# A change to a kernel

A Trainium2 kernel in raw Bass. Each change is traced through the code before it is run; then its result is given, and at the end why.

## The inputs

The reference program's inputs, by name, type and shape:

~~~text
x: float32 [625, 768]
src: int32 [10000]
dst: int32 [10000]
edge_type_4: int32 [10000]
L0_gnn_W1: float32 [4, 768, 768]
L0_gnn_root1: float32 [768, 768]
L0_gnn_b1: float32 [768]
L0_gnn_W2: float32 [4, 768, 768]
L0_gnn_root2: float32 [768, 768]
L0_gnn_b2: float32 [768]
L0_gnn_W3: float32 [4, 768, 768]
L0_gnn_root3: float32 [768, 768]
L0_gnn_b3: float32 [768]
L1_gnn_W1: float32 [768, 768]
L1_gnn_b1: float32 [768]
L1_gnn_W2: float32 [768, 768]
L1_gnn_b2: float32 [768]
L2_gnn_W1: float32 [768, 1024]
L2_gnn_a_src1: float32 [4, 256]
L2_gnn_a_dst1: float32 [4, 256]
L2_gnn_b1: float32 [1024]
L2_gnn_g1: float32 [1024]
L2_gnn_be1: float32 [1024]
L2_gnn_Wr1: float32 [768, 1024]
L2_gnn_br1: float32 [1024]
L2_gnn_W2: float32 [1024, 768]
L2_gnn_a_src2: float32 [1, 768]
L2_gnn_a_dst2: float32 [1, 768]
L2_gnn_b2: float32 [768]
L2_gnn_g2: float32 [768]
L2_gnn_be2: float32 [768]
L2_gnn_Wr2: float32 [1024, 768]
L2_gnn_br2: float32 [768]
L3_gnn_W1: float32 [768, 768]
L3_gnn_a_src1: float32 [8, 96]
L3_gnn_a_dst1: float32 [8, 96]
L3_gnn_b1: float32 [768]
L3_gnn_W2: float32 [768, 768]
L3_gnn_a_src2: float32 [1, 768]
L3_gnn_a_dst2: float32 [1, 768]
L3_gnn_b2: float32 [768]
~~~

## The kernel

This version passes the check below. Parts that the changes do not touch are left out, as marked.

~~~python
from contextlib import ExitStack
import concourse.bass as bass
from concourse import mybir
F32 = mybir.dt.float32
F32R = mybir.dt.float32r
BF16 = mybir.dt.bfloat16
FP16 = mybir.dt.float16
I32 = mybir.dt.int32
I16 = mybir.dt.int16
ALU = mybir.AluOpType
ACT = mybir.ActivationFunctionType
AX = mybir.AxisListType
N = 625
D = 768
E = 10000
BP = 125
NB = N // BP
KC = D // 128
# ... lines 19 to 34 left out
HID = 1024
HEADS2, C2 = 4, 256
HEADS3, C3 = 8, 96
# ... lines 38 to 45 left out
PIECES = [(0, 384), (384, 384)]
K8 = HID // 128
# ... lines 48 to 56 left out
WPITCH = HW + 2 * HEADS3
BASE_L1 = RLAYERS * L0_CHUNKS
BASE_L2 = BASE_L1 + 2 * gemm_chunks(KC, PIECES)
BASE_L2B = BASE_L2 + 2 * gemm_chunks(KC, PIECES1)
BASE_L3 = BASE_L2B + 2 * gemm_chunks(K8, PIECES)
NCHUNKS = BASE_L3 + 2 * gemm_chunks(KC, PIECES)
# ... lines 63 to 65 left out
class Attention:
    def __init__(self, before, heads, c, k, pieces, residual, chunk, loops, events, kept):
# ... lines 68 to 84 left out
        self.head0 = g.head0 + g.heads if g else 0
# ... lines 86 to 88 left out
        if residual:
            first = list(range(NB)) if g is None else [2, 0, 1, 3, 4]
# ... lines 91 to 113 left out
    def parts_of_tile(self, j):
        return self.part0 + max(i for i, p in enumerate(self.parts) if p[1] == j) + 1
    def parts_of_turn(self, v):
        return self.part0 + max(i for i, p in enumerate(self.parts) if p[0] == v) + 1
    def blocks_of_turn(self, v):
        return self.tile0 * NB + min(4 * (v + 1), len(self.tiles) * NB)
    def turns_within(self, tiles):
        return self.turns if tiles == len(self.tiles) else tiles * NB // 4
    def pair_bank(self, h):
        return 5 if self.residual else 4 if self.by_head else 2
# ... lines 124 to 134 stand in the diff
A_ROWS = (("L2_gnn_a_src1", "L2_gnn_a_dst1"), ("L2_gnn_a_src2", "L2_gnn_a_dst2"),
          ("L3_gnn_a_src1", "L3_gnn_a_dst1"), ("L3_gnn_a_src2", "L3_gnn_a_dst2"))
PRE_RING = 4
def score_chunks():
    return [(i, p, k) for i, q in enumerate(LAYERS) for p in range(len(q.pieces)) for k in range(q.k)]
def score_slots():
    halves = [(1, 0, i) for i in range(H_UNITS)] + [(1, 1, i) for i in range(2 * NB, H_UNITS)]
    halves += [(2, 0, i) for i in range(1, H_UNITS)]
    chunks, table = list(range(len(PRE))), {}
# ... lines 144 to 151 left out
class Memory:
    def __init__(self, nc):
# ... lines 154 to 164 left out
        ah = xn + D * NB * 4
# ... lines 166 to 168 left out
        bias = h + 6208
        tail = bias + 9216
# ... lines 171 to 177 left out
        self.xn = at("x_nat", [128, NB, D], F32, xn)
# ... lines 179 to 185 left out
        self.bias0 = at("rgcn_bias", [128, RLAYERS, D], F32, bias)
# ... lines 187 to 238 left out
        self.before = at("strictly_before", [128, BP], BF16, tail + 3072)
# ... lines 240 to 256 left out
        self.xres = at("x_residual", [128, NB, D], F32, ah)
# ... lines 258 to 274 left out
        self.elu = at("elu_exp", [128, 2, NB, C3], F32, ah + 56416 + 8 * 4 * N)
# ... lines 276 to 278 left out
        self.par = [at("par0", [128, HID], F32, h), at("par1", [128, HID], F32, tail),
                    None, at("par3", [128, HID], F32, x + 40000)]
# ... lines 281 to 309 left out
def program(nc, x, src, dst, etype, weights, rgcn_bias, gcn_bias, vec, out):
    ctx = ExitStack()
    with ctx:
        nc.disable_value_cache = True
        mem = Memory(nc)
        ps = ctx.enter_context(nc.psum_tensor("psum", [128, 8 * 512], F32))
        def sem(name):
            return ctx.enter_context(nc.semaphore(name))
# ... lines 318 to 370 left out
        xT_lo_ready = sem("xT_lo_ready")
# ... lines 372 to 384 left out
        res_biased = sem("res_biased")
# ... lines 386 to 393 left out
        UNITS = 2 * NB
        T_L1 = UNITS * (1 + RLAYERS)
# ... lines 396 to 455 left out
                    out.append(("root",) + roots.pop(0))
            return out
        plan = adjacency_plan()
        block = ctx.enter_context(nc.Block())
        gemm_done = sem("gemm_done")
        gemm_read = sem("gemm_read")
        params_loaded = sem("params_loaded")
        b2_loaded = sem("b2_loaded")
        pre_loaded = [sem(f"pre_loaded{i}") for i in range(PRE_RING)]
        pre_rows_loaded = [sem(f"pre_rows_loaded{i}") for i in range(2)]
        pre_used = sem("pre_used")
        pre_sums = sem("pre_sums")
        sums_moved = sem("sums_moved")
        wa_ready = sem("wa_ready")
        al_split = sem("al_split")
        al_copied = sem("al_copied")
# ... lines 472 to 476 left out
        cols_ready = sem("cols_ready")
# ... lines 478 to 493 left out
        rows_added = sem("rows_added")
        bias_added = sem("bias_added")
        mask_done = sem("mask_done")
        mask_read = sem("mask_read")
# ... lines 498 to 504 stand in the diff
        last_biased = sem("last_biased")
        last_ready = sem("last_ready")
        T_Q = [T_L1 + (1 + i) * UNITS for i in range(4)]
        def score_pieces(off, width=N):
# ... lines 509 to 526 left out
        def made_by_vector(q, h, k):
            return scored(q, h, k) - LATE * (h if q is Q2 else HEADS3 if q is Q3 else 0)
        def made_late(h, k):
            return LATE * h + k - (NB - LATE) + 1
# ... lines 531 to 545 left out
        def bias_strip(h):
            return mem.par[1][0:BP, h * C3:(h + 1) * C3].rearrange("p (a c) -> p a c", a=1).to_broadcast([BP, NB, C3])
        def strip(h):
            return mem.resid[0:BP, :, h * C3:(h + 1) * C3]
        def unit_bank(q, u):
            a, width = q.units[u]
            return bank(q.out_bank(u), 0, width)
        def dest0(b):
            return mem.dest0[b % 2][0:BP, :]
        X8_BANKS = [4, 3] * 3 + [5, 6, 7, 4]
        EXPS_AHEAD = [(), range(NB), (), range(2)]
# ... lines 557 to 563 stand in the diff
            return mem.br1[0][0:BP, a:a + width] if a < HW else mem.br1[1][0:BP, a - HW:a - HW + width]
        def feat(q, m, h0=0, h1=None):
            v = mem.feat[0:BP, 0:NB * q.heads * q.w].rearrange("p (m h w) -> p m h w", m=NB, h=q.heads)
            return v[:, m, h0:q.heads if h1 is None else h1, 0:q.c]
        def feat_flat(q, m, a, e):
# ... lines 569 to 593 left out
        def _(sp):
            for i, v in enumerate((src, dst, etype)):
                sp.dma_start(mem.edges_i[0:BP, i, :], v.rearrange("(p t) -> p t", t=ET)).then_inc(edges_loaded, 16)
            sp.dma_start(mem.xn[0:BP, :, :], x.rearrange("(m p) d -> p m d", p=BP)).then_inc(x_loaded, 16)
            sp.dma_start(mem.bias0[0:BP, :, :].rearrange("p l d -> p (l d)"),
                         rgcn_bias.rearrange("(a l) d -> a (l d)", a=1).to_broadcast([BP, RLAYERS * D])
# ... lines 600 to 611 left out
            for m in range(NB):
                sp.dma_start(mem.xres[0:BP, m, :], x.rearrange("(m p) d -> p m d", p=BP)[:, m, :]).then_inc(res_loaded, 16)
# ... lines 614 to 619 left out
            sp.dma_start(mem.bias1[0:BP, :, :].rearrange("p l d -> p (l d)"),
                         gcn_bias.rearrange("(a l) d -> a (l d)", a=1).to_broadcast([BP, 2 * D])
# ... lines 622 to 628 left out
            for m in range(NB - 1):
                sp.wait_ge(normed[5], m + 1)
                sp.dma_start(o[:, m, :], mem.xres[0:BP, m, :]).then_inc(stored, 16)
            sp.wait_ge(half_normed, 1)
            sp.dma_start(o[:, NB - 1, HW:D], mem.xres[0:BP, NB - 1, HW:D]).then_inc(stored, 16)
            sp.wait_ge(stored, 16 * (NB + 1))
        @block.gpsimd
        def _(pool):
# ... lines 637 to 742 left out
            def q0_gain(b):
                pool.wait_ge(normed[2], b + 1)
                nc.gpsimd.tensor_tensor(dest0(b), dest0(b), mem.par[1][0:BP, :], ALU.mult).then_inc(gained, 1)
# ... lines 746 to 753 left out
            pool.wait_ge(params_loaded, 16 * 3)
# ... lines 755 to 769 left out
            def skip_row(m):
                x = mem.xres[0:BP, m, :]
                nc.gpsimd.tensor_tensor(x, x, mem.par[3][0:BP, 0:D], ALU.add).then_inc(rows_added, 1)
            def q1_residual(m):
                r = mem.resid[0:BP, m, 0:D]
                pool.wait_ge(gemm_read, Q1.gemm0 + NB * (len(Q1.pieces) + 1) + m + 1)
                nc.gpsimd.tensor_tensor(r, r, mem.xres[0:BP, m, :], ALU.add).then_inc(bias_added, 1)
            def q1_gain(b):
                pool.wait_ge(normed[3], b + 1)
                nc.gpsimd.tensor_tensor(mem.xres[0:BP, b, :], mem.xres[0:BP, b, :], mem.par[0][0:BP, 0:D], ALU.mult
                                        ).then_inc(gained, 1)
            split_to(Q1.chunk + 24)
            pool.wait_ge(params_loaded, 16 * 7)
            nc.gpsimd.tensor_tensor(mem.par[3][0:BP, 0:D], mem.par[3][0:BP, 0:D], mem.par0b[0:BP, :], ALU.add
# ... lines 784 to 787 left out
            split_to(Q1.end)
            pool.wait_ge(rows_added, 1 + NB)
            for b in range(NB):
                if b == NB - 1:
                    split_to(Q1.end + 3)
# ... lines 793 to 795 left out
            split_to(Q1.end + 7)
            q1_gain(NB - 1)
            split_to(Q2.end + 8)
            pool.wait_ge(params_loaded, 16 * 8)
            pool.wait_ge(tile_ready, made_by_vector(Q1, 0, NB - 1))
            late_counts = [mem.counts_f[0:BP, 0, :], mem.counts_f[0:BP, 1, :], mem.par0b[0:BP, 0:N]]
# ... lines 802 to 809 stand in the diff
                    nc.gpsimd.tensor_tensor(t, t, counts, ALU.mult).then_inc(late_ready, 1)
# ... lines 811 to 836 stand in the diff
                for i in range(2):
                    act.wait_ge(turned, u0 + (2 * m + i + 1))
                    u = unit(k, m, i)
                    nc.scalar.activation(unit_out(dst_hi, u), unit_in(turn_bank(2 * m + i, banks), u), func
                                         ).then_inc(xT_hi_ready, 1)
            act.wait_ge(consts_ready, 1)
            for r in range(NREL):
                ins = nc.scalar.activation(mem.cnt[:, r, NB - 1, :], mem.iota[:, :], ACT.Copy, scale=0.0)
            ins.then_inc(counts_cleared, 1)
            def read_bank(m):
                nc.scalar.activation(mem.packed[0:BP, m, 0:512], bank(m), ACT.Copy).then_inc(sweep_read, 1)
            def read_tails(s):
                act.wait_ge(sweep_done, s + 1)
                act.wait_ge(decoded, s * PER_SWEEP)
                nc.scalar.activation(mem.packed[0:BP, 0:4, 512:NC],
                                     bank(5).rearrange("p (m n) -> p m n", m=4)[:, :, 0:TAIL], ACT.Copy
                                     ).then_inc(sweep_read, 1)
                nc.scalar.activation(mem.packed[0:BP, 4, 512:NC], bank(6, 0, TAIL), ACT.Copy).then_inc(sweep_read, 1)
            def read_odd(s, m):
                t = mem.snapped[0:BP, m % 2, :]
                act.wait_ge(sweep_read, s * READS + (m + 3 if s == SWEEPS - 1 else READS))
                nc.scalar.activation(t, mem.packed[0:BP, m, :], ACT.Copy, bias=SNAP, scale=1.0 / BASE
# ... lines 859 to 864 left out
                nc.scalar.activation(o, t, ACT.Copy, bias=-SNAP).then_inc(odd_ready, 1)
            def root_out(f, m):
                act.wait_ge(early_root, f * NB + m + 1)
                nc.scalar.activation(mem.xn[0:BP, m, f * HW:(f + 1) * HW], bank(7, 0, HW), ACT.Copy
                                     ).then_inc(early_read, 1)
            def h_hi(i, m, u, scale=None):
                act.wait_ge(h_done, i + 1)
                p, slot = span(m), i % 2
                if scale is None:
                    nc.scalar.activation(mem.hh[0:p, slot, 0:HW], bank(ring_bank(u), 0, HW, p), ACT.Copy
                                         ).then_inc(h_hi_ready, 1)
                else:
                    nc.scalar.activation(mem.hh[0:p, slot, 0:HW], bank(ring_bank(u), 0, HW, p), ACT.Copy,
                                         scale=scale[0:p, m:m + 1]).then_inc(h_hi_ready, 1)
            def first_split(a, e):
                for c in range(a, e):
# ... lines 881 to 883 left out
                    nc.scalar.activation(mem.wh[:, c % WRING, :], mem.raw[:, c % RAW, :], ACT.Copy
                                         ).then_inc(w_hi_ready, 1)
            def sources(tiles):
                act.wait_ge(negatives_ready, 1)
                at = MADE_BY_ACT.index(tiles[0])
                for i, (s, t) in enumerate(tiles):
# ... lines 890 to 892 left out
                    nc.scalar.activation(mem.apart[:, (at + i) % 4, :], mem.iota[:, 0:BP], ACT.Abs, bias=mem.neg_src[:, n:n + 1]
                                         ).then_inc(apart_ready, 1)
                for i, (s, t) in enumerate(tiles):
                    n = s * GROUP + t
                    act.wait_ge(apart_ready, at + i + 1)
                    nc.scalar.activation(mem.oh_src[:, n, 0:BP], mem.apart[:, (at + i) % 4, :], ACT.Relu,
                                         bias=mem.s_val[:, n:n + 1], scale=mem.neg_val[:, n:n + 1]).then_inc(source_ready, 1)
            def copy_sources(a, e):
# ... lines 901 to 908 left out
                nc.scalar.activation(flat[:, a * (BP + 1):e * (BP + 1)],
                                     flat[:, bass.ds(copied[0] + a * (BP + 1), (e - a) * (BP + 1))], ACT.Copy
# ... lines 911 to 939 left out
            def counts_cast(r, m):
                act.wait_ge(decoded, (SWEEPS - 1) * PER_SWEEP + m + 1)
                p = span(m)
                nc.scalar.activation(mem.adj[r][0:p, m, :], mem.cnt[0:p, r, m, :], ACT.Identity,
                                     bias=mem.offset[0:p, r // 2:r // 2 + 1]).then_inc(adj_ready, 1)
            read_odd(SWEEPS - 1, 1)
            for i in range(H_LAYER):
# ... lines 947 to 955 left out
                if i == NB - 1:
                    nc.scalar.activation(mem.ctot[0:BP, :, :], mem.cnt[0:BP, 0, :, 0:N], ACT.Identity,
                                         bias=mem.offset[0:BP, 0:1]).then_inc(ctot_begun, 1)
# ... lines 959 to 1006 left out
            def norm(n, source, dest):
                def stage(m):
                    act.wait_ge(shift_ready[n], m + 1)
                    nc.scalar.activation(dest(m), source(m), ACT.Identity, bias=mem.shift[0:BP, m:m + 1],
                                         scale=mem.std[0:BP, m:m + 1]).then_inc(normed[n], 1)
# ... lines 1012 to 1019 left out
            def gcn_hi(layer, n):
                act.wait_ge(h_done, H_L1 + layer * 2 * NB + n + 1)
                s = n % NB
                nc.scalar.activation(gcn_slot(mem.gh, s, n), bank(GCN_RING[layer][n], 0, HW, span(s)), ACT.Copy,
                                     scale=mem.dinv[0:span(s), s:s + 1]).then_inc(h_hi_ready, 1)
            def turn_hi_g(p):
                act.wait_ge(turned, T_L1 + p + 1)
                u = unit(KC, *G_UNITS[p])
                nc.scalar.activation(unit_out(mem.xh, u), unit_in(G_BANKS[p], u), ACT.Relu).then_inc(xT_hi_ready, 1)
# ... lines 1029 to 1034 left out
            def load_row(name, row, width):
                act.dma_start(row[0:BP, 0:width],
                              vec[name].rearrange("(a n) -> a n", a=1).to_broadcast([BP, width])
                              ).then_inc(params_loaded, 16)
# ... lines 1039 to 1046 left out
            def keep_row(h):
                act.wait_ge(row_sent, h + 1)
                a = row_col(Q0)
                nc.scalar.activation(kept_row(h), ps[0:BP, a:a + N], ACT.Copy, scale=1.0 - SLOPE).then_inc(row_kept, 1)
            def keep_flat(q, h):
                if apart(q, h):
                    act.wait_ge(flat_sent, h)
                else:
                    act.wait_ge(pair_sent, q.head0 + h - HEADS2 + 1)
                nc.scalar.activation(blocks(flat_row(h)), pair_row(q, h, 1)[:, :, 0:BP], ACT.Copy).then_inc(flat_kept, 1)
            def source_exp(q, h, k):
                t = source_tile(q, h, k)
                act.wait_ge(tile_scored, scored(q, h, k))
                nc.scalar.activation(t, t, ACT.Exp, bias=mem.al_src2[0:BP, k, h:h + 1]).then_inc(tile_exp, 1)
            def source_below(h, k):
                t = source_tile(Q2, h, k)
                act.wait_ge(tile_scored, scored(Q2, h, k))
                nc.scalar.activation(t, t, ACT.Relu, bias=mem.al_neg2[0:BP, k, h:h + 1], scale=-1.0).then_inc(below_zero, 1)
            def source_exp_below(h, k):
                t = source_tile(Q2, h, k)
                act.wait_ge(below_zero, made_late(h, k))
                nc.scalar.activation(t, t, ACT.Exp, scale=-1.0).then_inc(tile_exp, 1)
# ... lines 1069 to 1079 left out
            def feature_product(q, loads={}):
                n = len(q.pieces)
                for g, bank_ in enumerate(q.banks[0:NB * n]):
                    piece, m = g // NB, g % NB
                    if m == 0 and piece:
                        split_hi(q.chunk + (piece + 1) * q.k + 8)
                    elif g == NB - 1:
                        split_hi(q.chunk + WRING)
                    act.wait_ge(gemm_done, q.gemm0 + g + 1)
                    if g < NB:
                        ins = nc.scalar.activation(mem.al[0:BP, m, 0:2 * q.heads], bank(bank_, HW, HW + 2 * q.heads), ACT.Copy)
                        if g == NB - 1:
                            ins.then_inc(al_ready, 1)
                    a, width = q.pieces[piece % n]
                    b = bank(bank_, 0, width)
                    if a % q.c == 0 and width % q.c == 0:
                        ins = nc.scalar.activation(feat(q, m, a // q.c, (a + width) // q.c),
                                                   b.rearrange("p (h c) -> p h c", c=q.c), ACT.Copy)
                    else:
                        for h, p, e, off in features_of(q, (a, width)):
                            ins = nc.scalar.activation(feat_flat(q, m, h * q.w + p, h * q.w + e),
                                                       b[:, off:off + e - p], ACT.Copy)
                    ins.then_inc(gemm_read, 1)
                    if g == NB - 1:
                        act.wait_ge(al_turned, q.index + 1)
                        w, a = 2 * q.heads, row_col(q)
                        nc.scalar.activation(mem.al_T[0:w, 0:4 * BP], ps[0:w, a:a + 4 * BP], ACT.Copy)
                        nc.scalar.activation(mem.al_T[0:w, 4 * BP:N], ps[0:w, a + 512:a + 512 + BP], ACT.Copy).then_inc(al_copied, 1)
                        if q.index:
                            split_hi(q.chunk + q.k + 10)
                            if not q.by_head:
                                keep_flat(q, 0)
                            for k in EXPS_AHEAD[q.index]:
                                source_exp(q, 0, k)
                        else:
                            split_hi(q.chunk + q.k + 8)
                    elif piece == 1 and q is Q2 and m == 2:
                        keep_flat(q, 0)
                    elif piece == 1 and q is Q3 and m < NB - len(EXPS_AHEAD[3]):
                        source_exp(q, 0, len(EXPS_AHEAD[3]) + m)
                    if g in loads:
                        load_row(*loads[g])
                    if m == NB - 1:
                        for step, h in q.kept_after.get(piece, ()):
                            split_hi(q.chunk + q.k + step + 7)
                            keep_row(h)
# ... lines 1126 to 1135 left out
            def out_scaled(q, u, dest):
# ... lines 1137 to 1144 left out
                nc.scalar.activation(dest, bank(q.out_bank(u), 0, width), ACT.Copy, scale=z).then_inc(part_read, 1)
            def turn_hi_unit(u0, k, dst_hi, n, banks):
                act.wait_ge(turned, u0 + n + 1)
                u = unit(k, n // 2, n % 2)
                nc.scalar.activation(unit_out(dst_hi, u), unit_in(turn_bank(n, banks), u), ACT.Copy).then_inc(xT_hi_ready, 1)
            par = mem.par
            act.wait_ge(out_done, OUT_L1 + NB)
            act.wait_ge(sums_moved, 1)
            for args in (("L2_gnn_b1", par[0], HID), ("L2_gnn_g1", par[1], HID)):
                load_row(*args)
            in_steps((std(1), 0), (hi(T_Q[0], KC, mem.xh), 1), (norm(1, x_nat, x_res), 0))
            split_hi(Q0.chunk + KC + 4)
            act.wait_ge(counts_kept, 1)
            def load_part(name, row, a, width, done):
                act.dma_start(row[0:BP, 0:width],
                              vec[name][a:a + width].rearrange("(a n) -> a n", a=1).to_broadcast([BP, width])
                              ).then_inc(done, 16)
            load_part("L2_gnn_br1", mem.br1[0], 0, HW, params_loaded)
            feature_product(Q0)
            split_hi(Q0.chunk + 26)
            act.wait_ge(max_done, HEADS2 * NB)
            load_part("L2_gnn_br1", mem.br1[1], HW, HID - HW, br1_loaded)
# ... lines 1167 to 1173 left out
            load_row("L2_gnn_be1", par[0], HID)
            def q0_read(j):
                h, b = Q0.tiles[j]
                if h == 0 and b >= 2:
                    act.wait_ge(layer_ready, b - 1)
                out_scaled(Q0, j, dest0(b)[:, h * C2:(h + 1) * C2])
            for j in range(4 * NB + 7):
# ... lines 1181 to 1191 left out
                if j - 1 in X8_AT:
                    turn_hi_unit(T_Q[1], K8, mem.xh8, X8_AT[j - 1], X8_BANKS)
                if j == 17:
                    split_hi(Q0.end + AHEAD)
            act.wait_ge(layer_ready, NB)
            load_part("L2_gnn_b2", par[1], 0, D, b2_loaded)
            split_hi(Q0.end + AHEAD)
            feature_product(Q1, {NB - 1: ("L2_gnn_br2", par[3], D), NB + 1: ("L2_gnn_be2", mem.par0b, D),
                                 NB + 3: ("L2_gnn_g2", par[0], D)})
            def q1_read(b, half):
# ... lines 1202 to 1204 left out
                out_scaled(Q1, 2 * b + half, mem.xres[0:BP, b, a:a + HW])
            split_hi(Q1.chunk + 25)
            for i in range(NB + 1):
                residual_read(Q1, i)
            for s in range(NB + 2):
                if s + 1 < NB:
                    residual_read(Q1, NB + s + 1)
                if s == NB - 1:
                    split_hi(Q1.end + 7)
                if s < NB:
                    q1_read(s, 0)
                elif s == NB:
                    split_hi(Q1.end + AHEAD)
                if 0 <= s - 2 < NB:
                    turn_hi(T_Q[2], KC, mem.xh, ACT.Copy, s - 2)
                if 0 <= s - 1 < NB:
                    std(4)(s - 1)
                    norm(4, x_res, x_res)(s - 1)
                if s < NB:
                    q1_read(s, 1)
                    std(3)(s)
# ... lines 1226 to 1242 stand in the diff
                act.wait_ge(turned, T_Q[3] + n + 1)
                nc.scalar.activation(unit_out(mem.xh, u), unit_in(X3_BANKS[n], u), ACT.Copy).then_inc(xT_hi_ready, 1)
            def head_read(h):
                act.wait_ge(z_ready, len(Q0.units) + NB + h + 1)
                for m in range(NB):
                    ins = nc.scalar.activation(strip(h)[:, m, :], head_out(h)[:, m, 0:C3], ACT.Copy,
                                               scale=mem.z[0:BP, m, h % 2:h % 2 + 1])
                ins.then_inc(part_read, 1)
            def head_exps(h):
# ... lines 1252 to 1258 stand in the diff
            head_exps(0)
            for h in range(HEADS3):
                if h == LAST:
                    for n in range(NB):
# ... lines 1263 to 1265 left out
                if h + 1 < HEADS3:
                    keep_flat(Q2, h + 1)
                    head_exps(h + 1)
                if h:
                    elu_exp(h - 1)
                split_hi(min(chunks_split[0] + 3, Q2.end + AHEAD))
# ... lines 1272 to 1278 stand in the diff
                norm(5, x_nat, x_res)(s)
            std(5)(NB - 1)
            norm(5, lambda m: x_nat(m)[:, 0:HW], lambda m: x_res(m)[:, 0:HW])(NB - 1)
            act.wait_ge(normed[5], NB)
            act.dma_start(out.rearrange("(m p) d -> p m d", p=BP)[:, NB - 1, 0:HW], mem.xres[0:BP, NB - 1, 0:HW]
                          ).then_inc(stored, 16)
        @block.vector
        def _(dve):
# ... lines 1287 to 1291 left out
            def turn_lo(u0, k, dst_hi, dst_lo, relu, m, banks=RING_BANKS):
                for i in range(2):
# ... lines 1294 to 1301 left out
                    ins.then_inc(xT_lo_ready, 1)
            dve.wait_ge(edges_loaded, 48)
            for i, t in enumerate((mem.src_f, mem.dst_f, mem.typ_f)):
# ... lines 1305 to 1343 left out
            def fill(b):
# ... lines 1345 to 1355 left out
                for k, data in enumerate((mem.key_h, mem.code_h)):
# ... lines 1357 to 1703 left out
            dve.wait_ge(xT_lo_ready, 2 * UNITS)
            extra_columns()
            for l in range(1, RLAYERS):
# ... lines 1707 to 1712 left out
                if l < RLAYERS - 1:
                    in_steps((lambda m: root_sum(l, 1, m), 0),
                             (lo(l * UNITS + UNITS, relu=True, banks=WIDE_BANKS), 1))
                    dve.wait_ge(xT_lo_ready, (l + 2) * UNITS)
# ... lines 1717 to 1723 left out
            dve.wait_ge(xT_lo_ready, T_L1)
# ... lines 1725 to 1728 left out
            def masks(n):
# ... lines 1730 to 1734 left out
                row = bank(7, 0, e - a)
# ... lines 1736 to 1759 left out
            def turn_lo_g(p):
                dve.wait_ge(xT_hi_ready, T_L1 + p + 1)
                u = unit(KC, *G_UNITS[p])
                nc.vector.scalar_tensor_tensor(unit_out(mem.xl, u), unit_in(G_BANKS[p], u), 0.0,
                                               unit_out(mem.xh, u).bitcast(F32), ALU.max, ALU.subtract
                                               ).then_inc(xT_lo_ready, 1)
            for layer in range(2):
# ... lines 1767 to 1774 left out
                if layer == 0:
# ... lines 1776 to 1780 left out
                    dve.wait_ge(xT_lo_ready, T_L1 + UNITS)
# ... lines 1782 to 1813 left out
            def largest(q, h, m):
# ... lines 1815 to 1817 left out
                elif m == 0:
                    dve.wait_ge(row_sent, q.head0 + h + 1)
# ... lines 1820 to 1827 left out
            def columns(q, h):
                dve.wait_ge(max_done, (q.head0 + h + 1) * NB)
# ... lines 1830 to 1834 left out
                ins.then_inc(cols_ready, 1)
# ... lines 1836 to 1854 left out
            def score(q, h, k):
                if k == 0:
                    dve.wait_ge(pair_sent, q.head0 + h - HEADS2 + 1)
                    dve.wait_ge(flat_kept, q.head0 + h - HEADS2 + 1)
# ... lines 1859 to 1863 left out
            def finish(q, h, k):
                cnt, t = mem.cnt_loop if q.loops else mem.ctot, source_tile(q, h, k)
                dve.wait_ge(tile_exp, scored(q, h, k))
                nc.vector.scalar_tensor_tensor(t, t, 1.0, cnt[0:BP, k, 0:N], ALU.min, ALU.mult).then_inc(tile_ready, 1)
# ... lines 1868 to 1878 left out
            def lo_unit(u0, k, dst_hi, dst_lo, n, banks):
                dve.wait_ge(xT_hi_ready, u0 + n + 1)
                u = unit(k, n // 2, n % 2)
                nc.vector.tensor_tensor(unit_out(dst_lo, u), unit_in(turn_bank(n, banks), u), unit_out(dst_hi, u).bitcast(F32),
                                        ALU.subtract).then_inc(xT_lo_ready, 1)
# ... lines 1884 to 1886 left out
            def q0_out(b):
                t, r = dest0(b), mem.resid[0:BP, b, :]
                dve.wait_ge(gained, b + 1)
                dve.wait_ge(params_loaded, 16 * 4)
                link(nc.vector.tensor_tensor(t, t, mem.par[0][0:BP, :], ALU.add))
                dve.wait_ge(bias_added, 11 + b)
                nc.vector.scalar_tensor_tensor(r, t, 0.0, r, ALU.max, ALU.add).then_inc(layer_ready, 1)
            def steep_or_flat(q, j):
                h, b = q.tiles[j]
                dve.wait_ge(cols_ready, h + 1)
# ... lines 1897 to 1908 left out
            def q1_feature_bias(m):
                dve.wait_ge(gemm_read, Q1.gemm0 + NB * len(Q1.pieces))
                f = feat_flat(Q1, m, 0, D)
                nc.vector.tensor_tensor(f, f, mem.par[1][0:BP, 0:D], ALU.add).then_inc(feat_biased, 1)
            scores_begin(Q0)
            dve.wait_ge(params_loaded, 16 * 3)
# ... lines 1915 to 1922 left out
            for j in range(4 * NB + 7):
# ... lines 1924 to 1943 left out
                if j - 1 in X8_AT:
                    lo_unit(T_Q[1], K8, mem.xh8, mem.xl8, X8_AT[j - 1], X8_BANKS)
            def q1_stat(b, half):
                dve.wait_ge(part_read, Q1.unit0 + 2 * b + half + 1)
                a = 0 if half else HW
                return stat(b, 1 - half, x_res(b, a, a + HW))
            def q1_out(b):
                t = x_res(b)
                dve.wait_ge(gained, NB + b + 1)
                link(nc.vector.tensor_tensor(t, t, mem.resid[0:BP, b, 0:D], ALU.add))
                stat(b, 0, x_res(b, 0, HW))
                link(stat(b, 1, x_res(b, HW, D)))
                var(4, b)
            scores_begin(Q1)
            scores_of(Q1, 0)
            for step in (score, finish):
                for k in range(NB):
                    step(Q1, 0, k)
# ... lines 1962 to 1964 left out
            for s in range(NB + 2):
                if s < NB:
                    dve.wait_ge(part_done, Q1.unit0 + 2 * s + 1)
                    inverse(mem.z[0:BP, s, 0:1], bank(Q1.out_bank(2 * s), HW, HW + 1), False).then_inc(z_ready, 1)
                    q1_stat(s, 0)
                if 0 <= s - 2 < NB:
                    turn_lo(T_Q[2], KC, mem.xh, mem.xl, False, s - 2)
# ... lines 1972 to 1983 left out
            def last_head():
                e, t, z = mem.elu[0:BP, LAST % 2, :, :], strip(LAST), mem.z[0:BP, :, LAST % 2:LAST % 2 + 1]
                dve.wait_ge(part_done, Q2.unit0 + HEADS3)
                link(inverse(mem.z[0:BP, :, LAST % 2], head_out(LAST)[:, :, C3], True))
                link(nc.vector.tensor_tensor(t, head_out(LAST)[:, :, 0:C3], z.to_broadcast([BP, NB, C3]), ALU.mult))
                nc.vector.tensor_tensor(t, t, bias_strip(LAST), ALU.add).then_inc(last_biased, 1)
                dve.wait_ge(elu_out, HEADS3)
                link(nc.vector.tensor_scalar(e, e, 1.0, -1.0, ALU.min, ALU.add))
                nc.vector.scalar_tensor_tensor(t, t, 0.0, e, ALU.max, ALU.add).then_inc(last_ready, 1)
            def turn_lo_x3(n):
                m, i = X3_UNITS[n]
                u = unit(KC, m, i)
                dve.wait_ge(xT_hi_ready, T_Q[3] + n + 1)
                nc.vector.tensor_tensor(unit_out(mem.xl, u), unit_in(X3_BANKS[n], u), unit_out(mem.xh, u).bitcast(F32),
                                        ALU.subtract).then_inc(xT_lo_ready, 1)
# ... lines 1999 to 2007 stand in the diff
            head_scores(0)
# ... lines 2009 to 2016 stand in the diff
                    head_scores(h + 1)
            for n in range(NB):
                turn_lo_x3(n)
            last_head()
# ... lines 2021 to 2023 left out
            def last_half(b, half):
                dve.wait_ge(part_done, Q3.unit0 + 2 * b + half + 1)
                a = 0 if half else HW
                t = mem.xn[0:BP, b, a:a + HW]
                dve.wait_ge(res_biased, b + 1)
                link(nc.vector.scalar_tensor_tensor(t, bank(Q3.out_bank(2 * b + half), 0, HW), mem.z[0:BP, b, 0:1],
# ... lines 2030 to 2032 left out
            scores_begin(Q3)
            scores_of(Q3, 0)
            for k in range(NB):
                score(Q3, 0, k)
                if k:
                    finish(Q3, 0, k - 1)
            finish(Q3, 0, NB - 1)
            for s in range(NB):
                dve.wait_ge(part_done, Q3.unit0 + 2 * s + 1)
                link(inverse(mem.z[0:BP, s, 0:1], bank(Q3.out_bank(2 * s), HW, HW + 1), True))
# ... lines 2043 to 2050 left out
        def _(pe):
            def of(t):
                return lambda m, c: t[0:BP, m, c * 128:(c + 1) * 128]
            def turn(k, column, u0, m, banks=RING_BANKS):
                for i in range(2):
                    q = 2 * m + i
                    used = [p for p in range(q) if turn_bank(p, banks) == turn_bank(q, banks)]
                    if used:
                        pe.wait_ge(xT_lo_ready, u0 + used[-1] + 1)
                    b = turn_bank(q, banks) * 512
                    for j, (c, _) in enumerate(unit(k, m, i)):
# ... lines 2062 to 2078 left out
            def aggregate(counts, s, slot, i, after_gemm, free=None, width=HW):
                pe.wait_ge(h_lo_ready, i + 1)
                p = span(s)
                for m in range(NB):
                    if s == 0 and free is not None:
                        pe.wait_ge(out_read, free + m + 1)
                    o, a = bank(m, 0, width), counts[0:p, s, nodes(m)]
# ... lines 2086 to 2092 left out
            def over_piece(counts, r, a, e):
                for s in range(NB):
                    ins = nc.tensor.matmul(ps[0:BX, 7 * 512:7 * 512 + e - a], mem.pick[0:BP, s, 0:BX],
                                           counts(s)[:, a:e], start=(s == 0), stop=(s == NB - 1))
                ins.then_inc(over_done, 1)
            def gcn_sum(layer, f, m):
                if m == 0:
                    pe.wait_ge(h_lo_ready, H_L1 + layer * 2 * NB + (f + 1) * NB)
                    if layer == 0 and f == 0:
                        pe.wait_ge(xT_lo_ready, T_L1)
# ... lines 2103 to 2167 left out
            def begin_first():
# ... lines 2169 to 2171 left out
                pe.wait_ge(xT_lo_ready, UNITS)
# ... lines 2173 to 2256 left out
            def product(l, f, i):
# ... lines 2258 to 2260 left out
                if l == 1 and f == 0 and i < 2:
                    pe.wait_ge(xT_lo_ready, UNITS + 2 * (i + 1))
# ... lines 2263 to 2267 left out
            def agg(l, f, i):
# ... lines 2269 to 2276 left out
                if l and f == 0 and i == 0:
                    pe.wait_ge(xT_lo_ready, (l + 1) * UNITS)
# ... lines 2279 to 2306 left out
            def turn_out(l):
                def stage(m):
                    pe.wait_ge(root_read, (l - 1) * 2 * NB + NB + m + 1)
                    turn(KC, of(mem.xn), l * UNITS + UNITS, m, WIDE_BANKS)
                    if m == NB - 2:
                        pe.wait_ge(xT_lo_ready, l * UNITS + UNITS + 2)
# ... lines 2313 to 2319 left out
            def gcn_product(layer, f, s):
# ... lines 2321 to 2324 left out
                elif layer == 0 and n == 2:
                    pe.wait_ge(xT_lo_ready, T_L1 - UNITS + 7)
                elif layer == 0:
                    pe.wait_ge(root_read, (RLAYERS - 1) * 2 * NB - 1 + n)
                if layer == 0 and f == 0:
                    pe.wait_ge(xT_lo_ready, T_L1 - UNITS + 2 * (s + 1))
                elif f == 0:
                    pe.wait_ge(xT_lo_ready, T_L1 + max(G_UNITS.index((s, 0)), G_UNITS.index((s, 1))) + 1)
# ... lines 2333 to 2366 left out
            def gcn_turn(p):
# ... lines 2368 to 2370 left out
                if used:
                    pe.wait_ge(xT_lo_ready, T_L1 + used[-1] + 1)
# ... lines 2373 to 2397 left out
            def first_piece(q, xh, xl, u0, m):
                pe.wait_ge(xT_lo_ready, u0 + (NB + m + 1 if q.index == 3 else 2 * (m + 1)))
# ... lines 2400 to 2450 left out
            def send_row(q, h):
                if h == 0:
                    pe.wait_ge(al_copied, q.index + 1)
                else:
                    pe.wait_ge(max_done, (q.head0 + h) * NB)
                w = 2 * q.heads
                for p, e, a, z in score_pieces(row_col(q)):
                    one, row = mem.row_sel[0:w, h:h + 1], mem.al_T[0:w, a:z]
                    if (z - a) % 2:
                        one, row = one.bitcast(F32), row.bitcast(F32)
                    ins = nc.tensor.matmul(ps[0:BP, p:e], one.to_broadcast([w, BP]), row, start=True, stop=True)
                ins.then_inc(row_sent, 1)
            def send_columns(q, h):
                pe.wait_ge(cols_ready, q.head0 + h + 1)
# ... lines 2465 to 2468 left out
                for i in (1, 0):
                    for m in range(NB):
                        row = mem.row12[0:BP, i, m, h:h + 1]
# ... lines 2472 to 2552 left out
            def turn_x3(n):
                m, i = X3_UNITS[n]
                if i:
                    pe.wait_ge(layer_ready, NB + LAST)
                    pe.wait_ge(last_ready, 1)
                else:
                    pe.wait_ge(layer_ready, NB + 4)
                    pe.wait_ge(max_done, (Q2.head0 + HEADS3) * NB)
                    if n >= 2:
                        pe.wait_ge(tile_scored, scored(Q2, LAST, NB - 1))
                used = [p for p in range(n) if X3_BANKS[p] == X3_BANKS[n]]
                if used:
                    pe.wait_ge(xT_lo_ready, T_Q[3] + used[-1] + 1)
# ... lines 2566 to 2590 left out
            def turn_unit(column, u0, n, k, banks):
                used = [p for p in range(n) if turn_bank(p, banks) == turn_bank(n, banks)]
                if used:
                    pe.wait_ge(xT_lo_ready, u0 + used[-1] + 1)
# ... lines 2595 to 2611 left out
            def turn_x8(n):
                pe.wait_ge(layer_ready, n // 2 + 1)
# ... lines 2614 to 2640 left out
            def turn_x2(m):
                if m == 0:
                    pe.wait_ge(tile_scored, scored(Q1, 0, NB - 1))
# ... lines 2644 to 2669 left out
            def q3_half(i, m):
                width = HW + 2 * Q3.heads
                o = bank(Q3.banks[m], 0, width)
                pe.wait_ge(xT_lo_ready, T_Q[3] + i * NB + m + 1)
                if i == 0 and m == 0:
                    pe.wait_ge(wa_ready, Q3.index + 1)
                    pe.wait_ge(part_read, Q2.unit0 + LAST)
                if i == 0 and m == NB - 1:
                    pe.wait_ge(last_biased, 1)
                for j in range(i * (KC // 2), (i + 1) * (KC // 2)):
                    if m == 0:
                        pe.wait_ge(w_lo_ready, Q3.chunk + j + 1)
# ... lines 2682 to 2752 left out
~~~

## The check

Each version is built for the chip and then run in the instruction-level simulator with its race detector on. The run must end, and the outputs must be finite and agree with the reference within bounds. A version can fail by a data race, a semaphore race, a deadlock, NaN or inf, wrong values, a read of memory that it has not written, or a refusal by the build. The simulator fills memory that was never written with NaN and refuses most reads of bytes that still belong to an earlier tile.

## Change 1, to the kernel above

~~~diff
--- before.py
+++ after.py
@@ -124,11 +124,12 @@
     def out_bank(self, u):
         return u % self.out_banks
 PAIR_EVENTS = {3: (("scores", 0),), 6: (("row", 0),), 16: (("send", 0),)}
+LONG_EVENTS = {3: (("scores", 0),), 6: (("row", 0),), 22: (("send", 0),)}
 HEAD_EVENTS = {2: (("scores", 0),), 5: (("row", 0),), 14: (("row", 1),), 23: (("row", 2),), 26: (("send", 0),)}
 Q0 = Attention(None, HEADS2, C2, KC, PIECES1, True, BASE_L2, True,
                {4: (("scores", 0),), 10: (("row", 0),), 20: (("row", 1),), 35: (("row", 2),), 50: (("row", 3),)},
                {0: ((1, 0), (4, 1)), 1: ((7, 2), (10, 3))})
-Q1 = Attention(Q0, 1, D, K8, PIECES, True, BASE_L2B, True, PAIR_EVENTS, {})
+Q1 = Attention(Q0, 1, D, K8, PIECES, True, BASE_L2B, True, LONG_EVENTS, {})
 Q2 = Attention(Q1, HEADS3, C3, KC, PIECES, False, BASE_L3, False, HEAD_EVENTS, {})
 Q3 = Attention(Q2, 1, D, KC, PIECES, False, BASE_L3 + 2 * KC, False, PAIR_EVENTS, {})
 LAYERS = (Q0, Q1, Q2, Q3)
@@ -498,7 +499,7 @@
         layer_ready = sem("layer_ready")
         elu_in = sem("elu_in")
         elu_out = sem("elu_out")
-        elu_pos = sem("elu_pos")
+        elu_neg = sem("elu_neg")
         elu_low = sem("elu_low")
         below_zero = sem("below_zero")
         late_ready = sem("late_ready")
@@ -557,7 +558,7 @@
         X3_UNITS = [(m, i) for i in range(2) for m in range(NB)]
         X3_BANKS = [2, 3, 4, 5, 6, 7, 5, 6, 7, 5]
         LAST = HEADS3 - 1
-        LATE = 3
+        LATE, COLUMNS_AT, FINISH_AT = 3, 2, 2
         Q0_BESIDE = {0: (4,), 1: (5,), 2: (6,), 3: (7,), 4: (8,), 5: (9,), 6: (10,), 7: (11,), 8: (12,), 10: (13,), 12: (14,)}
         X8_AT = {13: 0, 14: 1, 15: 2, 16: 3, 17: 4, 18: 5, 20: 6, 21: 7, 24: 8, 25: 9}
         def br1_row(a, width):
@@ -802,8 +803,13 @@
             for i, t in enumerate(late_counts):
                 nc.gpsimd.tensor_copy(t, mem.ctot[0:BP, NB - LATE + i, 0:N]).then_inc(rows_added, 1)
             pool.wait_ge(rows_added, 1 + NB + LATE)
-            def late_products(h):
-                for i, counts in enumerate(late_counts):
+            pool.wait_ge(params_loaded, 16 * 9)
+            pool.wait_ge(xT_lo_ready, T_Q[2] + UNITS)
+            for m in range(NB):
+                r = mem.xres[0:BP, m, :]
+                nc.gpsimd.tensor_tensor(r, r, mem.par[0][0:BP, 0:D], ALU.add).then_inc(res_biased, 1)
+            def late_products(h, a, e):
+                for i, counts in list(enumerate(late_counts))[a:e]:
                     k = NB - LATE + i
                     t = source_tile(Q2, h, k)
                     pool.wait_ge(tile_exp, scored(Q2, h, k))
@@ -811,26 +817,19 @@
             def unit_bias(h):
                 pool.wait_ge(part_read, Q2.unit0 + h + 1)
                 nc.gpsimd.tensor_tensor(strip(h), strip(h), bias_strip(h), ALU.add).then_inc(elu_in, 1)
-            def unit_sum(h):
+            def unit_max(h):
                 e, t = mem.elu[0:BP, h % 2, :, :], strip(h)
                 pool.wait_ge(elu_out, h + 1)
-                nc.gpsimd.tensor_scalar(e, e, 1.0, -1.0, ALU.min, ALU.add).then_inc(elu_low, 1)
-                pool.wait_ge(elu_low, h + 1)
-                pool.wait_ge(elu_pos, h + 1)
-                nc.gpsimd.tensor_tensor(t, t, e, ALU.add).then_inc(layer_ready, 1)
-            late_products(0)
+                nc.gpsimd.tensor_tensor(t, t, e, ALU.max).then_inc(layer_ready, 1)
+            late_products(0, 0, LATE)
             for h in range(LAST):
-                late_products(h + 1)
+                late_products(h + 1, 0, 1)
+                if h:
+                    unit_max(h - 1)
+                late_products(h + 1, 1, LATE)
                 unit_bias(h)
-                if h:
-                    unit_sum(h - 1)
-            unit_sum(LAST - 1)
+            unit_max(LAST - 1)
             split_to(NCHUNKS)
-            pool.wait_ge(params_loaded, 16 * 9)
-            pool.wait_ge(cols_ready, Q3.head0 + 1)
-            for m in range(NB):
-                r = mem.xres[0:BP, m, :]
-                nc.gpsimd.tensor_tensor(r, r, mem.par[1][0:BP, 0:D], ALU.add).then_inc(res_biased, 1)
         @block.scalar
         def _(act):
             def turn_hi(u0, k, dst_hi, func, m, banks=RING_BANKS):
@@ -1226,17 +1225,21 @@
                     norm(3, x_res, x_res)(s)
             load_row("L3_gnn_b1", par[1], D)
             split_hi(Q1.end + AHEAD)
-            feature_product(Q2)
+            feature_product(Q2, {NB - 1: ("L3_gnn_b2", par[0], D)})
             def elu_exp(h):
-                if h < LAST:
-                    act.wait_ge(elu_in, h + 1)
-                else:
-                    act.wait_ge(last_biased, 1)
+                e = mem.elu[0:BP, h % 2, :, :]
                 if h >= 2:
                     act.wait_ge(layer_ready, NB + h - 1)
-                nc.scalar.activation(mem.elu[0:BP, h % 2, :, :], strip(h), ACT.Exp).then_inc(elu_out, 1)
-                if h < LAST:
-                    nc.scalar.activation(strip(h), strip(h), ACT.Relu).then_inc(elu_pos, 1)
+                if h == LAST:
+                    act.wait_ge(last_biased, 1)
+                    nc.scalar.activation(e, strip(h), ACT.Exp).then_inc(elu_out, 1)
+                else:
+                    act.wait_ge(elu_in, h + 1)
+                    nc.scalar.activation(e, strip(h), ACT.Relu, scale=-1.0).then_inc(elu_neg, 1)
+                    act.wait_ge(elu_neg, h + 1)
+                    nc.scalar.activation(e, e, ACT.Exp, scale=-1.0).then_inc(elu_low, 1)
+                    act.wait_ge(elu_low, h + 1)
+                    nc.scalar.activation(e, e, ACT.Copy, bias=-1.0).then_inc(elu_out, 1)
             def turn_hi_x3(n):
                 m, i = X3_UNITS[n]
                 u = unit(KC, m, i)
@@ -1252,7 +1255,9 @@
                 for k in range(NB - LATE):
                     source_exp(Q2, h, k)
                 source_below(h, NB - LATE)
-                for k in range(NB - LATE, NB):
+                source_exp_below(h, NB - LATE)
+                source_below(h, NB - LATE + 1)
+                for k in range(NB - LATE + 1, NB):
                     if k + 1 < NB:
                         source_below(h, k + 1)
                     source_exp_below(h, k)
@@ -1272,7 +1277,6 @@
             elu_exp(LAST)
             for n in range(NB, 2 * NB):
                 turn_hi_x3(n)
-            load_row("L3_gnn_b2", par[1], D)
             feature_product(Q3)
             for s in range(NB - 1):
                 std(5)(s)
@@ -1999,9 +2003,12 @@
             scores_begin(Q2)
             def head_scores(h):
                 for k in range(NB):
-                    if k == NB - 1 and h + 2 < HEADS3:
+                    if k == COLUMNS_AT and h + 2 < HEADS3:
                         columns(Q2, h + 2)
                     score(Q2, h, k)
+                    if k == FINISH_AT:
+                        for i in range(NB - LATE):
+                            finish(Q2, h, i)
             scores_of(Q2, 0)
             scores_of(Q2, 1)
             maxima(Q2, 2)
@@ -2009,8 +2016,6 @@
             for h in range(HEADS3):
                 if h:
                     head_z(h - 1)
-                for k in range(NB - LATE):
-                    finish(Q2, h, k)
                 if h + 3 < HEADS3:
                     maxima(Q2, h + 3)
                 if h + 1 < HEADS3:
~~~

### Trace

1. The diff in order.
 - `LONG_EVENTS`: Q1's `("send", 0)` moves from step 16 to 22.
 - `elu_pos` becomes `elu_neg`.
 - `COLUMNS_AT, FINISH_AT = 2, 2` are added beside `LATE = 3`.
 - Pool: the `res_biased` loop moves ahead of Q2's late work, reads `mem.par[0]` instead of `mem.par[1]`, and waits on `params_loaded` 144 and `xT_lo_ready`. `late_products` takes a range, and `unit_sum` becomes `unit_max`.
 - Scalar: `L3_gnn_b2` goes to `par[0]` at g = NB-1 of Q2's product. `elu_exp` becomes Relu, Exp, Copy. The below/exp order in `head_exps` changes. The old `load_row` before Q3 goes.
 - Vector: `columns` runs at k = 2, and `finish` for k = 0, 1 runs inside `head_scores`.

2. `LONG_EVENTS`. Could the send come too late or never? The code that consumes the step numbers is left out. The send only moves later in PE's stream, and `HEAD_EVENTS` goes to 26 and Q0's to 50. Whether Q1 has a step 22 is not printed, so nothing can be charged to it.

3. The ELU arithmetic. For t = -2: Relu with scale -1 gives 2, Exp with scale -1 gives 0.135, Copy with bias -1 gives -0.865, and max(-2, -0.865) = -0.865. For t = 3: 0, then 1, then 0, and max is 3. Both are right, since exp(t)-1 ≥ t. The three Scalar steps on `e` are linked by `elu_neg` and `elu_low` at h+1, and each increments once per head, h = 0..6. `elu_low` no longer has a Pool producer, so its increments come from one engine.

4. Reuse of `mem.elu[.., h % 2, ..]`. Head h overwrites the slot of head h-2. The wait `layer_ready, NB + h - 1` is met by `unit_max(h-2)`: h = 2 needs 6, the first `unit_max`; h = 7 needs 12, `unit_max(5)`. For LAST, `last_biased` precedes the Exp and `elu_out` reaches 8, which `last_head` awaits. This closes.

5. Can Pool and Scalar block each other? Pool's trip h = 3 runs part of `late_products(4)`, `unit_max(2)`, the rest, and `unit_bias(3)`. `unit_max(2)` needs `elu_out` 3 from `elu_exp(2)`, which Scalar runs in trip 3 after `head_exps(4)`. `elu_exp(2)` needs `elu_in` 3, from `unit_bias(2)` in Pool's trip 2. `head_exps(4)` waits on scores and on its own `below_zero`, not on late products. First trip: h = 0 has no `unit_max`. Last: `unit_max(6)` runs after the loop, after `unit_bias(6)`. No cycle in printed lines.

6. `head_exps`. `made_late(h, k)` is 3h+k-1: at h = 0, k = 2, 3, 4 give 1, 2, 3. The new order is below 2, exp 2, below 3, below 4, exp 3, exp 4. Each exp's count has been issued before it, and `tile_exp` still rises in k order.

7. Vector. `head_scores(h)` scores k = 0, 1, 2, then finishes k = 0, 1. `finish` awaits `tile_exp` of k = 0, 1, whose exps need only scores 0 and 1 already issued. In loop trip h, `head_z(h-1)` still precedes `head_scores(h+1)`, so Scalar's reading of head h-1 is not held by the moved finish. `columns(Q2, h+2)` at k = 2 needs `maxima(h+2)`, run in trip h-1, or before the loop for h = 0 (`maxima(Q2, 2)`). This closes as far as lines are printed.

8. Moved `res_biased`. Does the in-place add on `xres` race with PE's x2 transposes? `pool.wait_ge(xT_lo_ready, T_Q[2] + UNITS)` means all ten units were transposed and consumed, so `xres` is free. `last_half` still awaits `res_biased, b + 1`. This closes.

9. Is `par[0]` free for b2? Its former contents, g2, are read by `q1_gain`. Vector's `q1_out` awaits `gained, NB + b + 1`, then `var(4)`, `std(4)`, `norm(4)`, the x2 transposes and Q2's gemms follow. Scalar issues the load after `gemm_done, Q2.gemm0 + 5`, whose tile m = 4 needs those units. The overwrite is ordered.

10. `params_loaded`, counted. b1 and g1 make 32, br1 48, be1 64, br2, be2 and g2 112, `L3_gnn_b1` 128, `L3_gnn_b2` 144. Pool waits on 16 * 8 after `split_to(Q2.end + 8)`, then on 16 * 9. Before the change load 9 was issued after `elu_exp(LAST)`, which follows Pool's `unit_bias` work and hence Pool's wait on 128. Now load 9 is issued at g = 4 of `feature_product(Q2)`.

11. Does anything order load 9 after load 8 has landed, or after Pool's wait on 128? Scalar's stream is `load_row("L3_gnn_b1", par[1], D)`, `split_hi(Q1.end + AHEAD)`, then groups 0 to 4, with waits on `gemm_done` and, at g = 4, `al_turned`. None of the printed lines there waits on `params_loaded`. Pool reaches its wait on 128 only past `split_to(Q2.end + 8)`, eight chunks beyond Q2's twelve, while g = 4 is the first piece's last group and needs only the first six chunks. So load 9 is not held behind that wait.

12. Can the increments mix? The Trainium skill's DMA page says completion is not FIFO per issuing engine, and that two DMAs in flight on one semaphore can satisfy a wait before the first has fully landed. From 112, eight parts of b1 and eight of b2 make 128. The wait on 128 can thus be met by different increments. The earlier code puts b2 of layer 2 on `b2_loaded` and the second br1 part on `br1_loaded`, keeping intermediate waits separate.

13. Does the following wait on 144 hide it? `unit_bias` and the `par[0]` reads come after 144, when both loads have landed, so Pool's values are right. `last_head` reads `par[1]` after `part_done` and later Pool-dependent work. Data are therefore sound, but the wait on 128 itself still has unordered increments.

14. Weighing. ELU, buffer reuse and the moved residual add close. The fault is the wait `pool.wait_ge(params_loaded, 16 * 8)` with load 9 in flight on the same semaphore, present on every schedule because no edge separates them. The forecast is a semaphore race. Residual doubt lies in the unseen consumer of step 22 and in left-out lines that might order the loads.

Verdict before the run: it fails with a semaphore race (chance of passing: 14 in 100).

### Result

The version was refused by the build.

~~~text
AssertionError: tensor_tensor on nc.gpsimd: max with in0 dt.float32, in1 dt.float32 and out dt.float32 has no Pool-engine datapath: with a floating-point out the Pool engine runs only pow, or add, subtract and mult on floating-point inputs (neuron-cc: NCC_IBIR766 "the Pool engine only supports pow/add/subtract/mult for float TensorTensor", or NCC_IXCG966 / NCC_IXCG083 when in0 is a 32- or 64-bit integer); use nc.vector.tensor_tensor
  line 2755, in kernel: program(nc, *aps[:7], dict(zip(VECTORS, aps[7:])), out)
  line 636, in program: @block.gpsimd
  line 828, in _: unit_max(h - 1)
  line 823, in unit_max: nc.gpsimd.tensor_tensor(t, t, e, ALU.max).then_inc(layer_ready, 1)
~~~

## Trying a fix

The build refuses `unit_max`: its `tensor_tensor` with `ALU.max` on float32 has no Pool datapath; only pow, add, subtract and mult are accepted. The change set this off by replacing `unit_sum`'s add. The other printed Pool `tensor_tensor` calls use add or mult. A repair must supply ELU with an allowed operation. Scalar already makes exp(min(t, 0)) - 1, so a Relu in place on `strip(h)` lets Pool add; this spares Vector's stream new waits. The Relu must complete before Pool reads, so `elu_neg` counts two per head. Separately, steps 11 and 12 find load 9 unordered with Pool's wait on 128. No printed Pool line needs `par[1]` before the wait on 144, so one wait on 144 can count both loads.

~~~diff
--- before.py
+++ after.py
@@ -798,5 +798,5 @@
             q1_gain(NB - 1)
             split_to(Q2.end + 8)
-            pool.wait_ge(params_loaded, 16 * 8)
+            pool.wait_ge(params_loaded, 16 * 9)
             pool.wait_ge(tile_ready, made_by_vector(Q1, 0, NB - 1))
             late_counts = [mem.counts_f[0:BP, 0, :], mem.counts_f[0:BP, 1, :], mem.par0b[0:BP, 0:N]]
@@ -804,5 +804,4 @@
                 nc.gpsimd.tensor_copy(t, mem.ctot[0:BP, NB - LATE + i, 0:N]).then_inc(rows_added, 1)
             pool.wait_ge(rows_added, 1 + NB + LATE)
-            pool.wait_ge(params_loaded, 16 * 9)
             pool.wait_ge(xT_lo_ready, T_Q[2] + UNITS)
             for m in range(NB):
@@ -821,5 +820,5 @@
                 e, t = mem.elu[0:BP, h % 2, :, :], strip(h)
                 pool.wait_ge(elu_out, h + 1)
-                nc.gpsimd.tensor_tensor(t, t, e, ALU.max).then_inc(layer_ready, 1)
+                nc.gpsimd.tensor_tensor(t, t, e, ALU.add).then_inc(layer_ready, 1)
             late_products(0, 0, LATE)
             for h in range(LAST):
@@ -1237,5 +1236,6 @@
                     act.wait_ge(elu_in, h + 1)
                     nc.scalar.activation(e, strip(h), ACT.Relu, scale=-1.0).then_inc(elu_neg, 1)
-                    act.wait_ge(elu_neg, h + 1)
+                    nc.scalar.activation(strip(h), strip(h), ACT.Relu).then_inc(elu_neg, 1)
+                    act.wait_ge(elu_neg, 2 * (h + 1))
                     nc.scalar.activation(e, e, ACT.Exp, scale=-1.0).then_inc(elu_low, 1)
                     act.wait_ge(elu_low, h + 1)
~~~

Pool then runs only add there. For t = -2 the sum is 0 - 0.865, and for t = 3 it is 3 + 0. `elu_neg` reaches 2(h + 1) before the Exp, so `elu_out` also covers the Relu on `strip(h)`. Waiting for 144 earlier adds no printed cycle, because load 9 needs none of the copies between. Left-out waits on `params_loaded`, the memory under `par[0]` and the unseen use of step 22 remain the risks. Chance of passing: 70 in 100.

The patched version passed the check.

The run confirms that the build accepts the add and that the check passes; the patched version was not run on a chip. It cures the refusal. The merged wait was never tested alone, so it is not proven. "needs `par[1]` before the wait on 144" is too wide: `q0_gain` reads its older contents, g1. Pool still joins the two tensors with one operation. Given up are the form that needs no Relu in place on `strip(h)`, which Scalar now runs as a fourth operation for each head before `LAST`, and the `late_counts` copies' overlap with load 9.

## Why change 1 failed

The rule comes from the message alone: with a floating-point output, a Pool `tensor_tensor` runs only a short list of operations, and `max` is not on it. The Trainium skill's GPSIMD page only steers elementwise `max` towards VectorE for speed, which is advice and not a prohibition. Before the change, `unit_sum` kept its minimum in a `tensor_scalar`, a different instruction, and joined the two tensors by an add.

On a chip. The build refuses this version, so no program exists and nothing reaches a chip.

The trace in hindsight. Step 3 checked `unit_max` as arithmetic and passed it without asking whether Pool has that operation. `ALU.max` was new among the printed Pool `tensor_tensor` calls and called for a legality check.

Step 4 miscounts: `NB + h - 1` at h = 7 is 5 + 6 = 11, not 12. Six calls, `unit_max(0)` to `unit_max(5)`, give 5 + 6 = 11, so its conclusion stands.

Steps 10 to 14 found a second suspicion at the wait for `16 * 8`. No run shows it, and step 14's "present on every schedule" was too strong, since it rests partly on left-out lines. Step 14 also repeats step 3's miss when it says that the ELU closes, and its forecast of a semaphore race is not what the build reported. The patched version removes the question: Pool's one wait for `16 * 9` there counts both loads.

To carry over. When a change gives a Pool `tensor_tensor` with a floating-point output a new ALU operation, check it against the message's list (pow, or add, subtract and mult on floating-point inputs) before tracing its arithmetic or its waits.
